# A change to a kernel

A Trainium2 kernel in raw Bass. Each change is traced through the code before it is run; then its result is given, and at the end why.

## The inputs

From the reference program:

~~~python
kernel_name = 'mk_recurrent_d1_jaxref_r8_2b962f'
~~~

The reference program's inputs, by name, type and shape:

~~~text
L0_attn_x: float32 [16, 256, 128]
L0_attn_wq: float32 [32, 4, 4]
L0_attn_wk: float32 [32, 4, 4]
L0_attn_wv: float32 [32, 4, 4]
L0_attn_wi: float32 [4, 384]
L0_attn_bi: float32 [4]
L0_attn_wf: float32 [4, 384]
L0_attn_bf: float32 [4]
L0_attn_ln_w: float32 [128]
L0_ffn_router_w: float32 [128, 8]
L0_ffn_router_b: float32 [8]
L0_ffn_w1: float32 [8, 128, 1024]
L0_ffn_b1: float32 [8, 1024]
L0_ffn_w2: float32 [8, 512, 128]
L0_ffn_b2: float32 [8, 128]
~~~

## The kernel

This version passes the check below. Parts that the changes do not touch are left out, as marked.

~~~python
from contextlib import ExitStack
import concourse.bass as bass
from concourse import mybir
F32 = mybir.dt.float32
F32R = mybir.dt.float32r
BF16 = mybir.dt.bfloat16
I32 = mybir.dt.int32
ALU = mybir.AluOpType
ACT = mybir.ActivationFunctionType
AX = mybir.AxisListType
P = 128
def mlstm_moe_block(nc, x, wq, wk, wv, wi, bi, wf, bf, ln_w, router_w, router_b, w1, b1, w2, b2, out):
    B, S, D = x.shape
    NTOK = B * S
    T = NTOK // P
    NH = bi.shape[0]
    DH = D // NH
    DA = DH + 1
    E = w1.shape[0]
    H2 = w1.shape[2]
    HID = H2 // 2
    HC = HID // P
    R = B * NH
    NBLK = T + E - 1
    WB = H2 + H2 // P
    NX = 4
    CH = 3
    DW = D + 1
    assert NBLK % CH == 0 and S == 2 * P and D == P and R == 64
    NCH = NBLK // CH
    XG = 4
    TG = T // XG
    LG = 2
    TL = T // LG
    BA = 14
    GROUPS = [(0, 4), (4, 4), (8, 3), (11, 3), (14, 2)]
    NG = len(GROUPS)
    GT = 8
    EPS_LN = 1e-5
    EPS_N = 1e-8
    GW = R - NH
    BIG = 3.0e38
    xs_dram = nc.dram_tensor("xs_sorted", (NBLK * P, DW), F32).ap()
    y_dram = nc.dram_tensor("y_tokens", (NTOK, D), F32).ap()
# ... lines 45 to 48 left out
    with ctx:
        def sb(name, shape, dt=F32):
            return ctx.enter_context(nc.sbuf_tensor(name, shape, dt))
        def sem(name):
            return ctx.enter_context(nc.semaphore(name))
        x_sb = sb("x_sb", [P, T, D])
        xw = sb("xw", [P, T, DW])
        xn = xw[:, :, 0:D]
        yg = xn
        xnT = sb("xnT", [P, NTOK])
        u_all = sb("u_all", [P, T, NH, DA])
        w1_sb = sb("w1_sb", [P, E, WB])
# ... lines 61 to 66 left out
        ident = sb("ident", [P, P])
# ... lines 68 to 70 left out
        zeros = sb("zeros", [P, S])
        block4 = sb("block4", [P, P])
        head_mask = sb("head_mask", [P, NH, DA])
        pick_f = sb("pick_f", [P, R])
        pick = sb("pick", [P, R], F32R)
        desc8 = sb("desc8", [P, E])
        blk_start = sb("blk_start", [P, NBLK])
        nat = sb("nat", [P, 3, 4])
        natbd = sb("natbd", [P, 3, P])
        wbd = sb("wbd", [P, 3, P])
        vmean = sb("vmean", [P, NH])
        wvk = sb("wvk", [P, 2, P])
        gates_raw = sb("gates_raw", [2 * NH, 3 * D])
        gates_w = sb("gates_w", [2 * NH, D])
        gate_cols = sb("gate_cols", [P, GW + P])
        gate_bias = sb("gate_bias", [1, 2 * R])
        rw_sb = sb("rw_sb", [P, E])
        rb_sb = sb("rb_sb", [P, E])
        gamma = sb("gamma", [P, D])
        b1_nat = sb("b1_nat", [E * H2 // P, P])
        b_parts = sb("b_parts", [P, E * D], BF16)
        stats = sb("stats", [P, T, 6])
        mv = sb("mv", [P, T, 2])
        NR = 64
        veps = sb("veps", [P, NR])
# ... lines 96 to 99 left out
        rstd = sb("rstd", [P, T])
        nmr = sb("nmr", [P, T])
        lg = sb("lg", [P, T, E])
        r1 = sb("r1", [P, T, E])
        rmax = sb("rmax", [P, T])
        oh = sb("oh", [P, E, T], BF16)
        cnt = sb("cnt", [P, E, T])
        csum = sb("csum", [P, E, T])
        pos3 = sb("pos3", [P, E, T])
# ... lines 109 to 126 left out
        gg = sb("gg", [R, S])
# ... lines 128 to 130 left out
        eo_row = sb("eo_row", [R, P])
        w_row = sb("w_row", [R, P])
        fl_row = sb("fl_row", [R, S])
# ... lines 134 to 136 left out
        kT = sb("kT", [P, 2, S])
        va = sb("va", [P, 2, 2, NH, DA])
        vw = sb("vw", [P, 2, NH, DA])
        kt = sb("kt", [P, 2, P])
# ... lines 141 to 154 left out
        bank = [ctx.enter_context(nc.psum_tensor(f"bank{i}", [P, 512], F32)) for i in range(8)]
        s_x = [sem(f"s_x{i}") for i in range(XG)]
        s_small = sem("s_small")
        s_const = sem("s_const")
        s_bp = sem("s_bp")
        s_xna = sem("s_xna")
        s_rs = sem("s_rs")
        s_ig = sem("s_ig")
        s_zero = sem("s_zero")
# ... lines 164 to 166 left out
        s_chain = sem("s_chain")
        s_nat = sem("s_nat")
        s_wT = sem("s_wT")
        s_wbd = sem("s_wbd")
# ... lines 171 to 174 left out
        s_lg = sem("s_lg")
        s_gp = sem("s_gp")
        s_oh = sem("s_oh")
        s_cnt = sem("s_cnt")
# ... lines 179 to 181 left out
        s_b1 = sem("s_b1")
        s_wc = sem("s_wc")
        s_wv = sem("s_wv")
        s_hg = sem("s_hg")
        s_abs = sem("s_abs")
# ... lines 187 to 189 left out
        s_mm = sem("s_mm")
        s_rows = sem("s_rows")
        s_tmp = sem("s_tmp")
        s_tm = sem("s_tm")
        s_qkp = sem("s_qkp")
        s_qke = sem("s_qke")
        s_vp = sem("s_vp")
        s_ve = sem("s_ve")
        s_ve2 = sem("s_ve2")
# ... lines 199 to 204 left out
        s_stp = sem("s_stp")
        s_st = sem("s_st")
        s_o = sem("s_o")
        s_oe = sem("s_oe")
        s_ones = sem("s_ones")
# ... lines 210 to 224 left out
        NSMALL = 12
        block = ctx.enter_context(nc.Block())
        @block.sync
        def _(sp):
            for i in range(XG):
                sp.dma_start(x_sb[:, i * TG:(i + 1) * TG, :], x_t[:, i * TG:(i + 1) * TG, :]).then_inc(s_x[i], 16)
            for e in range(E):
                sp.dma_start(w1_sb[:, e, 0:H2], w1[e]).then_inc(s_w1, 16)
            sp.dma_start(w2_sb[:, :].rearrange("p (e c d) -> p e c d", e=E, c=HC),
                         w2.rearrange("e (c p) d -> p e c d", p=P)).then_inc(s_w2, 16)
            sp.wait_ge(s_id, 3)
            sp.dma_start(xs_dram.rearrange("(n p) d -> p n d", p=P),
                         pad_row[:, :].unsqueeze(1).to_broadcast([P, NBLK, DW])).then_inc(s_fill, 16)
            sp.wait_ge(s_scat, 16 * T)
            for c in range(NCH):
                if c >= NX:
                    sp.wait_ge(s_xsp, (c - NX + 1) * CH)
                    sp.wait_ge(s_yst[c % NX], 16 * CH * (c // NX))
                sp.dma_start(xs_sb[:, c % NX, :, :],
                             xs_dram[c * CH * P:(c + 1) * CH * P, :].rearrange("(n p) d -> p n d", p=P)).then_inc(s_xs[c % NX], 16)
            for i in range(NX):
                sp.wait_ge(s_yst[i], 16 * CH * len(range(i, NCH, NX)))
            for g, (b0, nb) in enumerate(GROUPS):
                ts = slice(2 * b0, 2 * (b0 + nb))
                sp.dma_start(yg[:, ts, :], y_t[:, ts, :]).then_inc(s_yg[g], 16)
            for g, (b0, nb) in enumerate(GROUPS):
                ts = slice(2 * b0, 2 * (b0 + nb))
                sp.wait_ge(s_fin, g + 1)
                sp.dma_start(out_t[:, ts, :], yg[:, ts, :]).then_inc(s_out, 16)
            sp.wait_ge(s_out, 16 * NG)
        @block.gpsimd
        def _(pool):
# ... lines 257 to 282 left out
            pool.affine_select(out=pick_f[:, :], in_=pick_f[:, :], compare_op=ALU.not_equal, fill=1.0,
                               base=-R, pattern=[[-1, R]], channel_multiplier=1).then_inc(s_const, 1)
            pool.memset(ones_bf[:, :], 1.0).then_inc(s_const, 1)
            pool.memset(onesrow[:, :], 1.0).then_inc(s_const, 1)
            pool.iota(desc8[:, :], [[-1, E]], base=E, channel_multiplier=0,
                      allow_small_or_imprecise_dtypes=True).then_inc(s_const, 1)
            pool.iota(blk_start[:, :], [[P, NBLK]], base=0, channel_multiplier=0,
                      allow_small_or_imprecise_dtypes=True).then_inc(s_const, 1)
            pool.memset(va[:, :, :, :, DH:DA], 1.0).then_inc(s_ones, 1)
            pool.memset(qm[:, :, :, :], 0.0).then_inc(s_ones, 1)
            pool.wait_ge(s_small, 16 * NSMALL)
            pool.memset(b_parts[:, :], 0.0).then_inc(s_bp, 1)
            pool.wait_ge(s_bp, 1)
# ... lines 296 to 337 left out
        def _(act):
# ... lines 339 to 343 left out
            for n, v in enumerate((bf, bi)):
                act.dma_start(gate_bias[0:1, n * R:(n + 1) * R].rearrange("p (b h) -> p b h", h=NH),
                              v.partition_broadcast(B).unsqueeze(0)).then_inc(s_small, 16)
            act.dma_start(rb_sb[:, :], router_b.partition_broadcast(P)).then_inc(s_small, 16)
            act.dma_start(gamma[:, :], ln_w.partition_broadcast(P)).then_inc(s_small, 16)
            act.dma_start(b1_nat[:, :], b1.rearrange("e (c p) -> (e c) p", p=P)).then_inc(s_small, 16)
            act.dma_start(b_f, b2.rearrange("e d -> (e d)").unsqueeze(0)).then_inc(s_small, 16)
            for g in range(LG):
                act.wait_ge(s_rs, g + 1)
                for t in range(g * TL + 1, (g + 1) * TL, 2):
                    act.activation(xn[:, t, :], x_sb[:, t, :], ACT.Identity, scale=rstd[:, t:t + 1],
                                   bias=nmr[:, t:t + 1]).then_inc(s_xna, 1)
                    if t % 4 == 3 and t // 4 >= 1:
                        q = t // 4 - 1
                        act.wait_ge(s_xT, q + 1)
                        act.activation(xnT[:, q * 512:(q + 1) * 512], bank[q % 2][:, :], ACT.Copy).then_inc(s_xTe, 1)
            q = T // 4 - 1
            act.wait_ge(s_xT, q + 1)
            act.activation(xnT[:, q * 512:(q + 1) * 512], bank[q % 2][:, :], ACT.Copy).then_inc(s_xTe, 1)
            act.wait_ge(s_gp, 1)
            act.activation(ga[:, :], bank[6][0:R, 0:S], ACT.Abs).then_inc(s_abs, 1)
            act.wait_ge(s_abs, 1)
            act.activation(gb[:, :], ga[:, :], ACT.Exp, scale=-1.0).then_inc(s_u, 1)
            act.activation(ig[:, :], bank[6][R:2 * R, 0:S], ACT.Copy).then_inc(s_ig, 1)
            act.wait_ge(s_w, 1)
            act.activation(lf[:, :], gc[:, :], ACT.Ln).then_inc(s_ln, 1)
            act.wait_ge(s_mm, 2)
            act.activation(w_row[:, :], gg[:, 0:P], ACT.Exp, bias=nm[:, P - 1:P]).then_inc(s_rows, 1)
            act.activation(eo_row[:, :], mm[:, P:S], ACT.Exp, scale=-1.0, bias=mm[:, P - 1:P]).then_inc(s_rows, 1)
            act.activation(fl_row[:, :], ga[:, :], ACT.Exp, scale=-1.0).then_inc(s_rows, 1)
            def evac_qk(b):
                act.wait_ge(s_qkp, b + 1)
                if b >= 2:
                    act.wait_ge(s_o, b - 1)
                act.activation(kT[:, b % 2, :], bank[0][:, S:2 * S], ACT.Copy)
                for h in range(NH):
                    hs = slice(h * DH, (h + 1) * DH)
                    act.activation(qm[hs, b % 2, h, :], bank[0][hs, 0:S], ACT.Copy)
                act.activation(q1[:, b % 2, :], bank[0][:, P:S], ACT.Copy).then_inc(s_qke, 1)
            def decay(b):
                act.wait_ge(s_mb, b + 1)
                act.wait_ge(s_tm, 1)
                if b >= 2:
                    act.wait_ge(s_cm, 2 * (b - 1))
                for k in range(2):
                    for h in range(NH):
                        src = bank[2 + h // 2][:, (h % 2) * S + k * P:(h % 2) * S + (k + 1) * P]
                        last = act.activation(dm[:, b % 2, k, h, :], src, ACT.Exp,
                                              bias=tm[:, k, NH * b + h:NH * b + h + 1])
                    last.then_inc(s_dm, 1)
            def attention(b0, b1_):
                evac_qk(b0)
                decay(b0)
                for b in range(b0, b1_):
                    if b + 1 < b1_:
                        evac_qk(b + 1)
                        decay(b + 1)
# ... lines 401 to 403 left out
            def copy_w(j):
                e = act.value_load(bexp_i[0:1, j:j + 1], min_val=0, max_val=E - 1)
                if j >= 2:
                    act.wait_ge(s_uu, j - 1)
                act.activation(wc[:, j % 2, HID:WB], w1_sb[:, bass.ds(e, 1), HID:WB], ACT.Copy).then_inc(s_wc, 1)
            act.wait_ge(s_w1, 16 * E)
            act.wait_ge(s_b1, 1)
# ... lines 411 to 431 left out
        def _(dve):
            chain = [0]
            def link(ins):
                chain[0] += 1
                ins.then_inc(s_chain, 1)
                dve.wait_ge(s_chain, chain[0])
            def rsqrt(v, n):
                a, b, y, y2 = ra[:, 0:n], rb_[:, 0:n], ry[:, 0:n], ry2[:, 0:n]
                link(dve.tensor_scalar(a.bitcast(I32), v.bitcast(I32), 1, None, ALU.logical_shift_right))
                link(dve.tensor_scalar(y.bitcast(I32), a.bitcast(I32), -1.0, float(0x5F3759DF), ALU.mult, ALU.add))
                for _ in range(3):
                    link(dve.tensor_tensor(a, y, y, ALU.mult))
                    link(dve.scalar_tensor_tensor(b, a, -0.5, v, ALU.mult, ALU.mult))
                    link(dve.scalar_tensor_tensor(y2, b, 1.5, y, ALU.add, ALU.mult))
                    y, y2 = y2, y
                return y
            for g in range(LG):
                for t in range(g * TL, (g + 1) * TL):
                    if t % TG == 0:
                        dve.wait_ge(s_x[t // TG], 16)
                    last = dve.bn_stats(stats[:, t, :], x_sb[:, t, :])
                link(last)
# ... lines 454 to 456 left out
                gs = slice(g * TL, (g + 1) * TL)
                link(dve.tensor_scalar(veps[:, 0:TL], mv[:, gs, 1], EPS_LN, None, ALU.add))
                y = rsqrt(veps[:, 0:TL], TL)
                link(dve.tensor_copy(rstd[:, gs], y))
                dve.scalar_tensor_tensor(nmr[:, gs], mv[:, gs, 0], -1.0, rstd[:, gs], ALU.mult, ALU.mult).then_inc(s_rs, 1)
                dve.wait_ge(s_rs, g + 1)
                for t in range(g * TL, (g + 1) * TL, 2):
                    dve.tensor_scalar(xn[:, t, :], x_sb[:, t, :], rstd[:, t:t + 1], nmr[:, t:t + 1],
                                      ALU.mult, ALU.add).then_inc(s_xn, 1)
                if g == 0:
                    dve.wait_ge(s_small, 16 * NSMALL)
                    dve.wait_ge(s_const, 17)
                    for n in range(3):
                        dve.tensor_tensor(natbd[:, n, :].rearrange("p (g i) -> p g i", i=4),
                                          block4[:, :].rearrange("p (g i) -> p g i", i=4),
                                          nat[:, n, :].unsqueeze(1).to_broadcast([P, P // 4, 4]),
                                          ALU.mult).then_inc(s_nat, 1)
                    link(dve.tensor_tensor(gates_w[:, :], gates_raw[:, 0:D], gates_raw[:, D:2 * D], ALU.add))
                    dve.tensor_tensor(gates_raw[:, 0:D], gates_w[:, :], gates_raw[:, 2 * D:3 * D], ALU.add).then_inc(s_nat, 1)
                    dve.memset(gate_cols[:, :], 0.0).then_inc(s_chain, 1)
                    chain[0] += 1
                    dve.tensor_copy(pick[:, :], pick_f[:, :]).then_inc(s_nat, 1)
                    dve.tensor_scalar(gamma[:, :], gamma[:, :], 1.0, None, ALU.add).then_inc(s_chain, 1)
                    chain[0] += 1
                    dve.wait_ge(s_wT, 1)
                    link(dve.tensor_copy(wbd[:, :, :], bank[4][:, 0:3 * P].rearrange("p (n m) -> p n m", n=3)))
                    dve.tensor_copy(w1_sb[:, :, H2:WB], bank[5][:, 0:E * (WB - H2)].rearrange("p (e c) -> p e c", e=E)).then_inc(s_b1, 1)
                    link(dve.tensor_copy(gate_cols[:, GW + R:GW + R + NH], bank[4][:, 3 * P:3 * P + NH]))
                    link(dve.tensor_copy(gate_cols[:, GW:GW + NH], bank[4][:, 3 * P + NH:3 * P + 2 * NH]))
                    link(dve.tensor_scalar(wvk[:, 1, :], wbd[:, 1, :], float(DH) ** -0.5, None, ALU.mult))
                    link(dve.tensor_reduce(vmean[:, :], wbd[:, 2, :].rearrange("p (h d) -> p h d", h=NH), AX.X, ALU.add))
                    link(dve.tensor_scalar(vmean[:, :], vmean[:, :], -1.0 / DH, None, ALU.mult))
                    dve.tensor_tensor(wvk[:, 0, :].rearrange("p (h d) -> p h d", h=NH),
                                      wbd[:, 2, :].rearrange("p (h d) -> p h d", h=NH),
                                      vmean[:, :].unsqueeze(2).to_broadcast([P, NH, DH]), ALU.add).then_inc(s_wbd, 1)
            dve.wait_ge(s_lg, 1)
            link(dve.tensor_tensor(lg[:, :, :], bank[2][:, 0:T * E].rearrange("p (t e) -> p t e", e=E),
                                   rb_sb[:, :].unsqueeze(1).to_broadcast([P, T, E]), ALU.add))
            link(dve.tensor_reduce(rmax[:, :], lg[:, :, :], AX.X, ALU.max))
            link(dve.tensor_tensor(r1[:, :, :], lg[:, :, :], rmax[:, :].unsqueeze(2).to_broadcast([P, T, E]), ALU.is_equal))
            link(dve.tensor_tensor(lg[:, :, :], r1[:, :, :], desc8[:, :].unsqueeze(1).to_broadcast([P, T, E]), ALU.mult))
            link(dve.tensor_reduce(rmax[:, :], lg[:, :, :], AX.X, ALU.max))
            dve.tensor_tensor(oh[:, :, :].rearrange("p e t -> p t e"), rmax[:, :].unsqueeze(2).to_broadcast([P, T, E]),
                              desc8[:, :].unsqueeze(1).to_broadcast([P, T, E]), ALU.is_equal).then_inc(s_oh, 1)
            dve.wait_ge(s_u, 1)
            link(dve.tensor_scalar(gc[:, :], gb[:, :], 1.0, None, ALU.add))
            dve.scalar_tensor_tensor(gb[:, :], gc[:, :], -1.0, gb[:, :], ALU.add, ALU.subtract).then_inc(s_w, 1)
            dve.wait_ge(s_cnt, 1)
            link(dve.tensor_copy(cnt[:, :, :], bank[3][:, 0:E * T].rearrange("p (e t) -> p e t", e=E)))
            link(dve.tensor_copy(pos3[:, :, :], bank[3][:, E * T:2 * E * T].rearrange("p (e t) -> p e t", e=E)))
# ... lines 507 to 513 left out
            link(dve.tensor_tensor_scan(mm[:, :], gg[:, :], gg[:, :], -BIG, ALU.max, ALU.max))
            dve.tensor_tensor(ga[:, :], fsum[:, :], mm[:, :], ALU.add).then_inc(s_mm, 1)
            link(dve.tensor_scalar(nm[:, :], mm[:, :], -1.0, None, ALU.mult))
            link(dve.tensor_copy(nm2[0:R, :], nm[:, :]))
            dve.tensor_tensor(nm2[R:2 * R, :], nm[:, :], nm2[0:R, :].bitcast(F32), ALU.subtract).then_inc(s_mm, 1)
            dve.wait_ge(s_tmp, 1)
            dve.tensor_copy(tm[:, :, :], bank[7][:, 0:6 * R].rearrange("p (n r) -> p n r", n=6)).then_inc(s_tm, 1)
            dve.wait_ge(s_tm, 1)
            dve.wait_ge(s_ones, 2)
            dve.wait_ge(s_bp, 7)
            def routing(part):
# ... lines 525 to 549 left out
            def evac_v(b):
                dve.wait_ge(s_vp, b + 1)
                if b >= 2:
                    dve.wait_ge(s_o, b - 1)
                    dve.wait_ge(s_vw, b - 1)
                dve.tensor_copy(va[:, b % 2, :, :, 0:DH],
                                bank[1][:, :].rearrange("p (k h d) -> p k h d", k=2, d=DH)[:, :, 0:NH, :]).then_inc(s_ve, 1)
                dve.tensor_copy(kt[:, b % 2, :], bank[1][:, P:2 * P]).then_inc(s_ve2, 1)
            def scores(b):
                for k in range(2):
                    dve.wait_ge(s_sc, 2 * b + k + 1)
                    dve.wait_ge(s_dsel, 2 * b + k + 1)
                    if b >= 2:
                        dve.wait_ge(s_o, b - 1)
                    dve.tensor_tensor(cm[:, b % 2, k, :, :], dm[:, b % 2, k, :, :],
                                      bank[4 + k][:, :].rearrange("p (h s) -> p h s", h=NH), ALU.mult).then_inc(s_cm, 1)
            def state(b):
                dve.wait_ge(s_stp, b + 1)
                if b >= 2:
                    dve.wait_ge(s_o, b - 1)
                dve.tensor_tensor(st[:, b % 2, :, :], head_mask[:, :, :],
                                  bank[6][:, 0:NH * DA].rearrange("p (h d) -> p h d", h=NH), ALU.mult).then_inc(s_st, 1)
            def outputs(b):
                dve.wait_ge(s_o, b + 1)
                hd = "p (h d) -> p h d"
                n = NH * DA
                dve.tensor_copy(u_all[:, 2 * b, :, :], bank[7][:, 0:n].rearrange(hd, h=NH))
                link(dve.tensor_tensor(ot[:, :, :], bank[7][:, 2 * n:3 * n].rearrange(hd, h=NH),
                                       tm[:, 2, NH * b:NH * (b + 1)].unsqueeze(2).to_broadcast([P, NH, DA]), ALU.mult))
                dve.tensor_tensor(u_all[:, 2 * b + 1, :, :], ot[:, :, :], bank[7][:, n:2 * n].rearrange(hd, h=NH),
                                  ALU.add).then_inc(s_oe, 1)
            def attention(b0, b1_):
                evac_v(b0)
                for b in range(b0, b1_):
                    state(b)
                    scores(b)
                    if b + 1 < b1_:
                        evac_v(b + 1)
                    outputs(b)
                    if b in (0, 1, 2):
                        routing(b)
# ... lines 591 to 621 left out
            def finish(g):
                b0, nb = GROUPS[g]
                ts = slice(2 * b0, 2 * (b0 + nb))
                y = yg[:, ts, :]
                hd = "p t (h d) -> p t h d"
                dve.wait_ge(s_yg[g], 16)
                link(dve.tensor_tensor(y.rearrange(hd, h=NH), y.rearrange(hd, h=NH), u_all[:, ts, :, 0:DH], ALU.mult))
                dve.tensor_tensor(y, y, x_sb[:, ts, :], ALU.add).then_inc(s_fin, 1)
            attention(0, BA)
            def evac_xs(j):
                dve.wait_ge(s_xsp, j + 1)
                if j >= 2:
                    dve.wait_ge(s_h, j - 1)
                dve.tensor_copy(xsT[:, j % 2, :], bank[4][:, 0:P]).then_inc(s_xse, 1)
            def product(j):
                dve.wait_ge(s_th, j + 1)
                dve.wait_ge(s_h, j + 1)
                if j >= 2:
                    dve.wait_ge(s_yp, j - 1)
                for c in range(HC):
                    last = dve.scalar_tensor_tensor(uT[:, j % 2, c, :], bank[2 * (j % 2)][:, c * P:(c + 1) * P],
                                                    wc[:, j % 2, H2 + c:H2 + c + 1], sg[:, j % 2, c, :], ALU.add, ALU.mult)
                last.then_inc(s_uu, 1)
            def evac_y(j):
                dve.wait_ge(s_sy, j + 1)
                c = j // CH - 2
                if c >= 0 and j % CH == 0:
                    dve.wait_ge(s_yst[c % NX], 16 * CH * (c // NX + 1))
                dve.tensor_tensor(ys_sb[:, (j // CH) % 2, j % CH, :], sy[:, j % 2, :], bank[6 + j % 2][:, 0:D], ALU.mult).then_inc(s_ye, 1)
            def copy_w(j):
                e = dve.value_load(bexp_i[0:1, j:j + 1], min_val=0, max_val=E - 1)
                if j >= 2:
                    dve.wait_ge(s_h, j - 1)
                dve.tensor_copy(wc[:, j % 2, 0:HID], w1_sb[:, bass.ds(e, 1), 0:HID]).then_inc(s_wv, 1)
# ... lines 656 to 675 left out
        def _(pe):
            def transposes(q):
                pe.wait_ge(s_xn, 2 * (q + 1))
                pe.wait_ge(s_xna, 2 * (q + 1))
                if q >= 2:
                    pe.wait_ge(s_xTe, q - 1)
                for i in range(4):
                    last = pe.transpose(bank[q % 2][:, i * P:(i + 1) * P], xn[:, 4 * q + i, :], ident[:, :])
                last.then_inc(s_xT, 1)
            def logits(q):
                pe.wait_ge(s_xTe, q + 1)
                for t in range(4 * q, 4 * q + 4):
                    last = pe.matmul(bank[2][:, t * E:(t + 1) * E], xnT[:, t * P:(t + 1) * P], rw_sb[:, :],
                                     start=True, stop=True)
                if q == T // 4 - 1:
                    last.then_inc(s_lg, 1)
            def gates(b):
                pe.matmul(bank[6][:, 0:S], gate_cols[:, GW - NH * b:GW - NH * b + P], xnT[:, b * S:(b + 1) * S],
                          start=(b == 0), stop=False)
            pe.wait_ge(s_const, 17)
            for q in range(T // 4):
                transposes(q)
                if q == 0:
                    pe.wait_ge(s_nat, 5)
                    for n in range(3):
                        pe.transpose(bank[4][:, n * P:(n + 1) * P], natbd[:, n, :], ident[:, :])
                    pe.transpose(bank[4][:, 3 * P:3 * P + 2 * NH], gates_raw[:, 0:D], ident[0:2 * NH, 0:2 * NH])
                    pe.transpose(bank[5][:, 0:E * (WB - H2)], b1_nat[:, :], ident[0:E * (WB - H2), 0:E * (WB - H2)]).then_inc(s_wT, 1)
                if q >= 1:
                    logits(q - 1)
                if q == T // 8:
                    pe.wait_ge(s_wbd, 1)
# ... lines 708 to 714 left out
            gates(B - 1)
            pe.matmul(bank[6][:, 0:S], gate_bias[0:1, :], onesrow[0:1, :], start=False, stop=True).then_inc(s_gp, 1)
            pe.wait_ge(s_oh, 1)
            ohf = oh[:, :, :].rearrange("p e t -> p (e t)")
            pe.matmul(bank[3][:, 0:E * T], ones_bf[:, :], ohf, start=True, stop=True)
            pe.matmul(bank[3][:, E * T:2 * E * T], tril[:, :], ohf, start=True, stop=True).then_inc(s_cnt, 1)
            pe.wait_ge(s_mm, 2)
            pe.wait_ge(s_rows, 3)
            idr = ident[0:R, 0:R]
            for n, v in enumerate((gg[:, 0:P], gg[:, P:S], eo_row[:, :], w_row[:, :], fl_row[:, 0:P], fl_row[:, P:S])):
                last = pe.transpose(bank[7][:, n * R:(n + 1) * R], v, idr)
            last.then_inc(s_tmp, 1)
            def project(b):
                xb = xnT[:, b * S:(b + 1) * S]
                if b >= 1:
                    pe.wait_ge(s_qke, b)
                pe.matmul(bank[0][:, 0:S], wbd[:, 0, :], xb, start=True, stop=True)
                pe.matmul(bank[0][:, S:2 * S], wvk[:, 1, :], xb, start=True, stop=True).then_inc(s_qkp, 1)
                if b >= 1:
                    pe.wait_ge(s_ve2, b)
                wv_k = wvk[:, :, :].rearrange("p n m -> p (n m)")
                pe.matmul(bank[1][:, 0:2 * P], xnT[:, b * S:b * S + P], wv_k, start=True, stop=True)
                pe.matmul(bank[1][:, 2 * P:3 * P], xnT[:, b * S + P:(b + 1) * S], wvk[:, 0, :], start=True, stop=True).then_inc(s_vp, 1)
                if b >= 1:
                    pe.wait_ge(s_dm, 2 * b)
                for h in range(NH):
                    r = NH * b + h
                    last = pe.matmul(bank[2 + h // 2][:, (h % 2) * S:(h % 2 + 1) * S],
                                     pick[:, r:r + 1].to_broadcast([P, P]), nm2[:, :], start=True, stop=True)
                last.then_inc(s_mb, 1)
            def attention(b0, b1_):
                project(b0)
                for b in range(b0, b1_):
                    pe.wait_ge(s_qke, b + 1)
                    if b >= 1:
                        pe.wait_ge(s_cm, 2 * b)
                    for k in range(2):
                        pe.matmul(bank[4 + k][:, :], kT[:, b % 2, k * P:(k + 1) * P],
                                  qm[:, b % 2, :, k * P:(k + 1) * P], start=True, stop=True).then_inc(s_sc, 1)
                    pe.wait_ge(s_vw, b + 1)
                    pe.wait_ge(s_ve2, b + 1)
                    if b >= 1:
                        pe.wait_ge(s_st, b)
                    pe.matmul(bank[6][:, 0:NH * DA], kt[:, b % 2, :],
                              vw[:, b % 2, :, :].rearrange("p h d -> p (h d)"), start=True, stop=True).then_inc(s_stp, 1)
                    if b + 1 < b1_:
                        project(b + 1)
                    if b >= 1:
                        pe.wait_ge(s_oe, b)
                    n = NH * DA
                    for k in range(2):
                        pe.wait_ge(s_cm, 2 * b + k + 1)
                        for h in range(NH):
                            pe.matmul(bank[7][:, k * n + h * DA:k * n + (h + 1) * DA], cm[:, b % 2, k, h, :],
                                      va[:, b % 2, k, h, :], start=True, stop=True)
                    pe.wait_ge(s_st, b + 1)
                    pe.matmul(bank[7][:, 2 * n:3 * n], q1[:, b % 2, :],
                              st[:, b % 2, :, :].rearrange("p h d -> p (h d)"), start=True, stop=True).then_inc(s_o, 1)
            pe.wait_ge(s_tm, 1)
            attention(0, BA)
            def rowsT(j):
                if j % CH == 0:
                    pe.wait_ge(s_xs[j // CH % NX], 16 * (j // CH // NX + 1))
                if j >= 1:
                    pe.wait_ge(s_xse, j)
                pe.transpose(bank[4][:, 0:P], xs_sb[:, j // CH % NX, j % CH, 0:D], ident[:, :]).then_inc(s_xsp, 1)
# ... lines 781 to 793 left out
            def down(j, e):
                pe.wait_ge(s_uu, j + 1)
                if j >= 2:
                    pe.wait_ge(s_ye, j - 1)
                yb = bank[6 + j % 2][:, 0:D]
                pe.matmul(yb, ones_bf[0:65, :], b_parts[0:65, bass.ds(e * D, D)], start=True, stop=False)
                for c in range(HC):
                    last = pe.matmul(yb, uT[:, j % 2, c, :], w2_sb[:, bass.ds(e * (HC * D) + c * D, D)],
                                     start=False, stop=(c == HC - 1))
                last.then_inc(s_yp, 1)
# ... lines 804 to 815 left out
_INS = ["L0_attn_x", "L0_attn_wq", "L0_attn_wk", "L0_attn_wv", "L0_attn_wi", "L0_attn_bi", "L0_attn_wf", "L0_attn_bf",
        "L0_attn_ln_w", "L0_ffn_router_w", "L0_ffn_router_b", "L0_ffn_w1", "L0_ffn_b1", "L0_ffn_w2", "L0_ffn_b2"]
def kernel(**inputs):
# ... lines 819 to 824 left out
    for name in _INS:
        a = _np.ascontiguousarray(inputs[name])
        arrays[f"in_{name}"] = a
        args.append(nc.dram_tensor(f"in_{name}", a.shape, _mybir.dt.from_np(a.dtype), kind="ExternalInput").ap())
    shape = tuple(inputs["L0_attn_x"].shape)
    out = nc.dram_tensor("out_x", shape, _mybir.dt.float32, kind="ExternalOutput").ap()
# ... lines 831 to 834 left out
~~~

## The check

Each version is built for the chip and then run in the instruction-level simulator with its race detector on. The run must end, and the outputs must be finite and agree with the reference within bounds. A version can fail by a data race, a semaphore race, a deadlock, NaN or inf, wrong values, a read of memory that it has not written, or a refusal by the build. The simulator fills memory that was never written with NaN and refuses most reads of bytes that still belong to an earlier tile. The race detector takes semaphore waits and drains, with what follows from them, as order. Queue order serves between TensorE's matmuls and transposes, except in the row-tile case below; on another engine it does not order a compute instruction's write after an earlier compute instruction's read, whatever the distance. It also counts as data races, when nothing orders them, two engines on one PSUM bank and 32-partition quadrant, reads included; two matmuls from different row tiles of one tiling mode into one bank and quadrant; and two Pool instructions in which different Q7 cores both read or both write the same 16 partitions, the cores being counted from each operand's start partition. A wait on an engine's compute instruction covers its earlier compute instructions. Most reads of SBUF or PSUM bytes last written under another tensor's name are refused, padding included.

## Change 1, to the kernel above

~~~diff
--- before.py
+++ after.py
@@ -77,9 +77,10 @@
         blk_start = sb("blk_start", [P, NBLK])
         nat = sb("nat", [P, 3, 4])
         natbd = sb("natbd", [P, 3, P])
-        wbd = sb("wbd", [P, 3, P])
+        wqk = sb("wqk", [P, P])
+        wbd = sb("wbd", [P, P])
         vmean = sb("vmean", [P, NH])
-        wvk = sb("wvk", [P, 2, P])
+        wvc = sb("wvc", [P, P])
         gates_raw = sb("gates_raw", [2 * NH, 3 * D])
         gates_w = sb("gates_w", [2 * NH, D])
         gate_cols = sb("gate_cols", [P, GW + P])
@@ -134,10 +135,8 @@
         tm = sb("tm", [P, 6, R])
         qm = sb("qm", [P, 2, NH, S])
         q1 = sb("q1", [P, 2, P])
-        kT = sb("kT", [P, 2, S])
         va = sb("va", [P, 2, 2, NH, DA])
         vw = sb("vw", [P, 2, NH, DA])
-        kt = sb("kt", [P, 2, P])
         dm = sb("dm", [P, 2, 2, NH, P])
         cm = sb("cm", [P, 2, 2, NH, P])
         st = sb("st", [P, 2, NH, DA])
@@ -167,7 +166,6 @@
         s_chain = sem("s_chain")
         s_nat = sem("s_nat")
         s_wT = sem("s_wT")
-        s_wbd = sem("s_wbd")
         s_gw = sem("s_gw")
         s_xn = sem("s_xn")
         s_xT = sem("s_xT")
@@ -179,8 +177,8 @@
         s_pos = sem("s_pos")
         s_scat = sem("s_scat")
         s_bexp = sem("s_bexp")
-        s_b1 = sem("s_b1")
         s_wc = sem("s_wc")
+        s_prep = sem("s_prep")
         s_wv = sem("s_wv")
         s_hg = sem("s_hg")
         s_abs = sem("s_abs")
@@ -195,7 +193,6 @@
         s_qke = sem("s_qke")
         s_vp = sem("s_vp")
         s_ve = sem("s_ve")
-        s_ve2 = sem("s_ve2")
         s_vw = sem("s_vw")
         s_mb = sem("s_mb")
         s_dm = sem("s_dm")
@@ -228,6 +225,7 @@
         def _(sp):
             for i in range(XG):
                 sp.dma_start(x_sb[:, i * TG:(i + 1) * TG, :], x_t[:, i * TG:(i + 1) * TG, :]).then_inc(s_x[i], 16)
+            sp.wait_ge(s_small, 16 * NSMALL)
             for e in range(E):
                 sp.dma_start(w1_sb[:, e, 0:H2], w1[e]).then_inc(s_w1, 16)
             sp.dma_start(w2_sb[:, :].rearrange("p (e c d) -> p e c d", e=E, c=HC),
@@ -246,6 +244,8 @@
                 sp.wait_ge(s_yst[i], 16 * CH * len(range(i, NCH, NX)))
             for g, (b0, nb) in enumerate(GROUPS):
                 ts = slice(2 * b0, 2 * (b0 + nb))
+                if b0 + nb > BA:
+                    sp.wait_ge(s_stp, b0 + nb)
                 sp.dma_start(yg[:, ts, :], y_t[:, ts, :]).then_inc(s_yg[g], 16)
             for g, (b0, nb) in enumerate(GROUPS):
                 ts = slice(2 * b0, 2 * (b0 + nb))
@@ -288,6 +288,18 @@
                       allow_small_or_imprecise_dtypes=True).then_inc(s_const, 1)
             pool.iota(blk_start[:, :], [[P, NBLK]], base=0, channel_multiplier=0,
                       allow_small_or_imprecise_dtypes=True).then_inc(s_const, 1)
+            pool.wait_ge(s_const, 17)
+            pool.wait_ge(s_small, 16 * NSMALL)
+            for n in range(3):
+                pool.tensor_tensor(natbd[:, n, :].rearrange("p (g i) -> p g i", i=4),
+                                   block4[:, :].rearrange("p (g i) -> p g i", i=4),
+                                   nat[:, n, :].unsqueeze(1).to_broadcast([P, P // 4, 4]), ALU.mult).then_inc(s_nat, 1)
+            pool.tensor_tensor(gates_w[:, :], gates_raw[:, 0:D], gates_raw[:, D:2 * D], ALU.add).then_inc(s_nat, 1)
+            pool.wait_ge(s_nat, 4)
+            pool.tensor_tensor(gates_raw[:, 0:D], gates_w[:, :], gates_raw[:, 2 * D:3 * D], ALU.add).then_inc(s_nat, 1)
+            pool.memset(gate_cols[:, :], 0.0).then_inc(s_prep, 1)
+            pool.tensor_copy(pick[:, :], pick_f[:, :]).then_inc(s_prep, 1)
+            pool.tensor_scalar(gamma[:, :], gamma[:, :], 1.0, None, ALU.add).then_inc(s_prep, 1)
             pool.memset(va[:, :, :, :, DH:DA], 1.0).then_inc(s_ones, 1)
             pool.memset(qm[:, :, :, :], 0.0).then_inc(s_ones, 1)
             pool.wait_ge(s_small, 16 * NSMALL)
@@ -348,6 +360,9 @@
             act.dma_start(gamma[:, :], ln_w.partition_broadcast(P)).then_inc(s_small, 16)
             act.dma_start(b1_nat[:, :], b1.rearrange("e (c p) -> (e c) p", p=P)).then_inc(s_small, 16)
             act.dma_start(b_f, b2.rearrange("e d -> (e d)").unsqueeze(0)).then_inc(s_small, 16)
+            act.wait_ge(s_zero, 1)
+            act.activation(w_row[:, :], zeros[0:R, 0:P], ACT.Exp).then_inc(s_abs, 1)
+            act.wait_ge(s_abs, 1)
             for g in range(LG):
                 act.wait_ge(s_rs, g + 1)
                 for t in range(g * TL + 1, (g + 1) * TL, 2):
@@ -362,7 +377,7 @@
             act.activation(xnT[:, q * 512:(q + 1) * 512], bank[q % 2][:, :], ACT.Copy).then_inc(s_xTe, 1)
             act.wait_ge(s_gp, 1)
             act.activation(ga[:, :], bank[6][0:R, 0:S], ACT.Abs).then_inc(s_abs, 1)
-            act.wait_ge(s_abs, 1)
+            act.wait_ge(s_abs, 2)
             act.activation(gb[:, :], ga[:, :], ACT.Exp, scale=-1.0).then_inc(s_u, 1)
             act.activation(ig[:, :], bank[6][R:2 * R, 0:S], ACT.Copy).then_inc(s_ig, 1)
             act.wait_ge(s_w, 1)
@@ -375,7 +390,6 @@
                 act.wait_ge(s_qkp, b + 1)
                 if b >= 2:
                     act.wait_ge(s_o, b - 1)
-                act.activation(kT[:, b % 2, :], bank[0][:, S:2 * S], ACT.Copy)
                 for h in range(NH):
                     hs = slice(h * DH, (h + 1) * DH)
                     act.activation(qm[hs, b % 2, h, :], bank[0][hs, 0:S], ACT.Copy)
@@ -407,7 +421,7 @@
                     act.wait_ge(s_uu, j - 1)
                 act.activation(wc[:, j % 2, HID:WB], w1_sb[:, bass.ds(e, 1), HID:WB], ACT.Copy).then_inc(s_wc, 1)
             act.wait_ge(s_w1, 16 * E)
-            act.wait_ge(s_b1, 1)
+            act.wait_ge(s_rs, LG)
             act.wait_ge(s_bexp, 1)
             copy_w(0)
             for j in range(NBLK + 1):
@@ -431,79 +445,80 @@
         @block.vector
         def _(dve):
             chain = [0]
-            def link(ins):
+            def link(ins, fill=None):
                 chain[0] += 1
                 ins.then_inc(s_chain, 1)
+                if fill:
+                    nxt = next(fill, None)
+                    if nxt is not None:
+                        chain[0] += 1
+                        nxt.then_inc(s_chain, 1)
                 dve.wait_ge(s_chain, chain[0])
-            def rsqrt(v, n):
+            def rsqrt(v, n, fill=None):
                 a, b, y, y2 = ra[:, 0:n], rb_[:, 0:n], ry[:, 0:n], ry2[:, 0:n]
-                link(dve.tensor_scalar(a.bitcast(I32), v.bitcast(I32), 1, None, ALU.logical_shift_right))
-                link(dve.tensor_scalar(y.bitcast(I32), a.bitcast(I32), -1.0, float(0x5F3759DF), ALU.mult, ALU.add))
+                link(dve.tensor_scalar(a.bitcast(I32), v.bitcast(I32), 1, None, ALU.logical_shift_right), fill)
+                link(dve.tensor_scalar(y.bitcast(I32), a.bitcast(I32), -1.0, float(0x5F3759DF), ALU.mult, ALU.add), fill)
                 for _ in range(3):
-                    link(dve.tensor_tensor(a, y, y, ALU.mult))
-                    link(dve.scalar_tensor_tensor(b, a, -0.5, v, ALU.mult, ALU.mult))
-                    link(dve.scalar_tensor_tensor(y2, b, 1.5, y, ALU.add, ALU.mult))
+                    link(dve.tensor_tensor(a, y, y, ALU.mult), fill)
+                    link(dve.scalar_tensor_tensor(b, a, -0.5, v, ALU.mult, ALU.mult), fill)
+                    link(dve.scalar_tensor_tensor(y2, b, 1.5, y, ALU.add, ALU.mult), fill)
                     y, y2 = y2, y
                 return y
-            for g in range(LG):
+            def tile_stats(g):
                 for t in range(g * TL, (g + 1) * TL):
                     if t % TG == 0:
                         dve.wait_ge(s_x[t // TG], 16)
-                    last = dve.bn_stats(stats[:, t, :], x_sb[:, t, :])
-                link(last)
+                    yield dve.bn_stats(stats[:, t, :], x_sb[:, t, :])
+            def weights():
+                dve.wait_ge(s_wT, 1)
+                dve.wait_ge(s_prep, 3)
+                yield dve.tensor_scalar(wqk[:, :], bank[4][:, 0:P], float(DH) ** -0.5, None, ALU.mult)
+                yield dve.tensor_copy(wbd[:, :], bank[4][:, P:2 * P])
+                yield dve.tensor_copy(gate_cols[:, GW + R:GW + R + NH], bank[4][:, 2 * P:2 * P + NH])
+                yield dve.tensor_copy(gate_cols[:, GW:GW + NH], bank[4][:, 2 * P + NH:2 * P + 2 * NH])
+                yield dve.tensor_reduce(vmean[:, :], wbd[:, :].rearrange("p (h d) -> p h d", h=NH), AX.X, ALU.add)
+                yield dve.tensor_scalar(vmean[:, :], vmean[:, :], -1.0 / DH, None, ALU.mult)
+                yield dve.tensor_tensor(wvc[:, :].rearrange("p (h d) -> p h d", h=NH),
+                                        wbd[:, :].rearrange("p (h d) -> p h d", h=NH),
+                                        vmean[:, :].unsqueeze(2).to_broadcast([P, NH, DH]), ALU.add)
+                yield dve.tensor_copy(w1_sb[:, :, H2:WB], bank[5][:, 0:E * (WB - H2)].rearrange("p (e c) -> p e c", e=E))
+            for ins in tile_stats(0):
+                last = ins
+            link(last)
+            for g in range(LG):
                 for t in range(g * TL, (g + 1) * TL):
                     last = dve.bn_aggr(mv[:, t, :], stats[:, t, :])
                 link(last)
+                fill = tile_stats(g + 1) if g + 1 < LG else weights()
                 gs = slice(g * TL, (g + 1) * TL)
-                link(dve.tensor_scalar(veps[:, 0:TL], mv[:, gs, 1], EPS_LN, None, ALU.add))
-                y = rsqrt(veps[:, 0:TL], TL)
-                link(dve.tensor_copy(rstd[:, gs], y))
+                link(dve.tensor_scalar(veps[:, 0:TL], mv[:, gs, 1], EPS_LN, None, ALU.add), fill)
+                y = rsqrt(veps[:, 0:TL], TL, fill)
+                link(dve.tensor_copy(rstd[:, gs], y), fill)
                 dve.scalar_tensor_tensor(nmr[:, gs], mv[:, gs, 0], -1.0, rstd[:, gs], ALU.mult, ALU.mult).then_inc(s_rs, 1)
                 dve.wait_ge(s_rs, g + 1)
                 for t in range(g * TL, (g + 1) * TL, 2):
                     dve.tensor_scalar(xn[:, t, :], x_sb[:, t, :], rstd[:, t:t + 1], nmr[:, t:t + 1],
                                       ALU.mult, ALU.add).then_inc(s_xn, 1)
-                if g == 0:
-                    dve.wait_ge(s_small, 16 * NSMALL)
-                    dve.wait_ge(s_const, 17)
-                    for n in range(3):
-                        dve.tensor_tensor(natbd[:, n, :].rearrange("p (g i) -> p g i", i=4),
-                                          block4[:, :].rearrange("p (g i) -> p g i", i=4),
-                                          nat[:, n, :].unsqueeze(1).to_broadcast([P, P // 4, 4]),
-                                          ALU.mult).then_inc(s_nat, 1)
-                    link(dve.tensor_tensor(gates_w[:, :], gates_raw[:, 0:D], gates_raw[:, D:2 * D], ALU.add))
-                    dve.tensor_tensor(gates_raw[:, 0:D], gates_w[:, :], gates_raw[:, 2 * D:3 * D], ALU.add).then_inc(s_nat, 1)
-                    dve.memset(gate_cols[:, :], 0.0).then_inc(s_chain, 1)
-                    chain[0] += 1
-                    dve.tensor_copy(pick[:, :], pick_f[:, :]).then_inc(s_nat, 1)
-                    dve.tensor_scalar(gamma[:, :], gamma[:, :], 1.0, None, ALU.add).then_inc(s_chain, 1)
-                    chain[0] += 1
-                    dve.wait_ge(s_wT, 1)
-                    link(dve.tensor_copy(wbd[:, :, :], bank[4][:, 0:3 * P].rearrange("p (n m) -> p n m", n=3)))
-                    dve.tensor_copy(w1_sb[:, :, H2:WB], bank[5][:, 0:E * (WB - H2)].rearrange("p (e c) -> p e c", e=E)).then_inc(s_b1, 1)
-                    link(dve.tensor_copy(gate_cols[:, GW + R:GW + R + NH], bank[4][:, 3 * P:3 * P + NH]))
-                    link(dve.tensor_copy(gate_cols[:, GW:GW + NH], bank[4][:, 3 * P + NH:3 * P + 2 * NH]))
-                    link(dve.tensor_scalar(wvk[:, 1, :], wbd[:, 1, :], float(DH) ** -0.5, None, ALU.mult))
-                    link(dve.tensor_reduce(vmean[:, :], wbd[:, 2, :].rearrange("p (h d) -> p h d", h=NH), AX.X, ALU.add))
-                    link(dve.tensor_scalar(vmean[:, :], vmean[:, :], -1.0 / DH, None, ALU.mult))
-                    dve.tensor_tensor(wvk[:, 0, :].rearrange("p (h d) -> p h d", h=NH),
-                                      wbd[:, 2, :].rearrange("p (h d) -> p h d", h=NH),
-                                      vmean[:, :].unsqueeze(2).to_broadcast([P, NH, DH]), ALU.add).then_inc(s_wbd, 1)
-            dve.wait_ge(s_lg, 1)
-            link(dve.tensor_tensor(lg[:, :, :], bank[2][:, 0:T * E].rearrange("p (t e) -> p t e", e=E),
-                                   rb_sb[:, :].unsqueeze(1).to_broadcast([P, T, E]), ALU.add))
-            link(dve.tensor_reduce(rmax[:, :], lg[:, :, :], AX.X, ALU.max))
-            link(dve.tensor_tensor(r1[:, :, :], lg[:, :, :], rmax[:, :].unsqueeze(2).to_broadcast([P, T, E]), ALU.is_equal))
-            link(dve.tensor_tensor(lg[:, :, :], r1[:, :, :], desc8[:, :].unsqueeze(1).to_broadcast([P, T, E]), ALU.mult))
-            link(dve.tensor_reduce(rmax[:, :], lg[:, :, :], AX.X, ALU.max))
-            dve.tensor_tensor(oh[:, :, :].rearrange("p e t -> p t e"), rmax[:, :].unsqueeze(2).to_broadcast([P, T, E]),
-                              desc8[:, :].unsqueeze(1).to_broadcast([P, T, E]), ALU.is_equal).then_inc(s_oh, 1)
+                for ins in fill:
+                    link(ins)
+            def route():
+                dve.wait_ge(s_lg, 1)
+                yield dve.tensor_tensor(lg[:, :, :], bank[2][:, 0:T * E].rearrange("p (t e) -> p t e", e=E),
+                                        rb_sb[:, :].unsqueeze(1).to_broadcast([P, T, E]), ALU.add)
+                yield dve.tensor_reduce(rmax[:, :], lg[:, :, :], AX.X, ALU.max)
+                yield dve.tensor_tensor(r1[:, :, :], lg[:, :, :], rmax[:, :].unsqueeze(2).to_broadcast([P, T, E]), ALU.is_equal)
+                yield dve.tensor_tensor(lg[:, :, :], r1[:, :, :], desc8[:, :].unsqueeze(1).to_broadcast([P, T, E]), ALU.mult)
+                yield dve.tensor_reduce(rmax[:, :], lg[:, :, :], AX.X, ALU.max)
+            router = route()
+            for _ in range(2):
+                link(next(router))
             dve.wait_ge(s_u, 1)
             link(dve.tensor_scalar(gc[:, :], gb[:, :], 1.0, None, ALU.add))
             dve.scalar_tensor_tensor(gb[:, :], gc[:, :], -1.0, gb[:, :], ALU.add, ALU.subtract).then_inc(s_w, 1)
-            dve.wait_ge(s_cnt, 1)
-            link(dve.tensor_copy(cnt[:, :, :], bank[3][:, 0:E * T].rearrange("p (e t) -> p e t", e=E)))
-            link(dve.tensor_copy(pos3[:, :, :], bank[3][:, E * T:2 * E * T].rearrange("p (e t) -> p e t", e=E)))
+            for ins in router:
+                link(ins)
+            dve.tensor_tensor(oh[:, :, :].rearrange("p e t -> p t e"), rmax[:, :].unsqueeze(2).to_broadcast([P, T, E]),
+                              desc8[:, :].unsqueeze(1).to_broadcast([P, T, E]), ALU.is_equal).then_inc(s_oh, 1)
             dve.wait_ge(s_ln, 1)
             dve.wait_ge(s_w, 1)
             link(dve.tensor_tensor(gc[:, :], gb[:, :], lf[:, :], ALU.subtract))
@@ -516,6 +531,9 @@
             link(dve.tensor_scalar(nm[:, :], mm[:, :], -1.0, None, ALU.mult))
             link(dve.tensor_copy(nm2[0:R, :], nm[:, :]))
             dve.tensor_tensor(nm2[R:2 * R, :], nm[:, :], nm2[0:R, :].bitcast(F32), ALU.subtract).then_inc(s_mm, 1)
+            dve.wait_ge(s_cnt, 1)
+            link(dve.tensor_copy(cnt[:, :, :], bank[3][:, 0:E * T].rearrange("p (e t) -> p e t", e=E)))
+            link(dve.tensor_copy(pos3[:, :, :], bank[3][:, E * T:2 * E * T].rearrange("p (e t) -> p e t", e=E)))
             dve.wait_ge(s_tmp, 1)
             dve.tensor_copy(tm[:, :, :], bank[7][:, 0:6 * R].rearrange("p (n r) -> p n r", n=6)).then_inc(s_tm, 1)
             dve.wait_ge(s_tm, 1)
@@ -553,8 +571,7 @@
                     dve.wait_ge(s_o, b - 1)
                     dve.wait_ge(s_vw, b - 1)
                 dve.tensor_copy(va[:, b % 2, :, :, 0:DH],
-                                bank[1][:, :].rearrange("p (k h d) -> p k h d", k=2, d=DH)[:, :, 0:NH, :]).then_inc(s_ve, 1)
-                dve.tensor_copy(kt[:, b % 2, :], bank[1][:, P:2 * P]).then_inc(s_ve2, 1)
+                                bank[1][:, 0:2 * P].rearrange("p (k h d) -> p k h d", k=2, d=DH)).then_inc(s_ve, 1)
             def scores(b):
                 for k in range(2):
                     dve.wait_ge(s_sc, 2 * b + k + 1)
@@ -693,18 +710,18 @@
                 pe.matmul(bank[6][:, 0:S], gate_cols[:, GW - NH * b:GW - NH * b + P], xnT[:, b * S:(b + 1) * S],
                           start=(b == 0), stop=False)
             pe.wait_ge(s_const, 17)
+            pe.wait_ge(s_small, 16 * NSMALL)
+            pe.wait_ge(s_nat, 5)
+            pe.matmul(bank[4][:, 0:P], natbd[:, 0, :], natbd[:, 1, :], start=True, stop=True)
+            pe.transpose(bank[4][:, P:2 * P], natbd[:, 2, :], ident[:, :])
+            pe.transpose(bank[4][:, 2 * P:2 * P + 2 * NH], gates_raw[:, 0:D], ident[0:2 * NH, 0:2 * NH])
+            pe.transpose(bank[5][:, 0:E * (WB - H2)], b1_nat[:, :], ident[0:E * (WB - H2), 0:E * (WB - H2)]).then_inc(s_wT, 1)
             for q in range(T // 4):
                 transposes(q)
-                if q == 0:
-                    pe.wait_ge(s_nat, 5)
-                    for n in range(3):
-                        pe.transpose(bank[4][:, n * P:(n + 1) * P], natbd[:, n, :], ident[:, :])
-                    pe.transpose(bank[4][:, 3 * P:3 * P + 2 * NH], gates_raw[:, 0:D], ident[0:2 * NH, 0:2 * NH])
-                    pe.transpose(bank[5][:, 0:E * (WB - H2)], b1_nat[:, :], ident[0:E * (WB - H2), 0:E * (WB - H2)]).then_inc(s_wT, 1)
                 if q >= 1:
                     logits(q - 1)
                 if q == T // 8:
-                    pe.wait_ge(s_wbd, 1)
+                    pe.wait_ge(s_rs, LG)
                     for b in range(2 * q):
                         gates(b)
                 elif q > T // 8:
@@ -718,23 +735,25 @@
             ohf = oh[:, :, :].rearrange("p e t -> p (e t)")
             pe.matmul(bank[3][:, 0:E * T], ones_bf[:, :], ohf, start=True, stop=True)
             pe.matmul(bank[3][:, E * T:2 * E * T], tril[:, :], ohf, start=True, stop=True).then_inc(s_cnt, 1)
-            pe.wait_ge(s_mm, 2)
-            pe.wait_ge(s_rows, 3)
-            idr = ident[0:R, 0:R]
-            for n, v in enumerate((gg[:, 0:P], gg[:, P:S], eo_row[:, :], w_row[:, :], fl_row[:, 0:P], fl_row[:, P:S])):
-                last = pe.transpose(bank[7][:, n * R:(n + 1) * R], v, idr)
-            last.then_inc(s_tmp, 1)
             def project(b):
                 xb = xnT[:, b * S:(b + 1) * S]
                 if b >= 1:
                     pe.wait_ge(s_qke, b)
-                pe.matmul(bank[0][:, 0:S], wbd[:, 0, :], xb, start=True, stop=True)
-                pe.matmul(bank[0][:, S:2 * S], wvk[:, 1, :], xb, start=True, stop=True).then_inc(s_qkp, 1)
+                pe.matmul(bank[0][:, 0:S], wqk[:, :], xb, start=True, stop=True).then_inc(s_qkp, 1)
                 if b >= 1:
-                    pe.wait_ge(s_ve2, b)
-                wv_k = wvk[:, :, :].rearrange("p n m -> p (n m)")
-                pe.matmul(bank[1][:, 0:2 * P], xnT[:, b * S:b * S + P], wv_k, start=True, stop=True)
-                pe.matmul(bank[1][:, 2 * P:3 * P], xnT[:, b * S + P:(b + 1) * S], wvk[:, 0, :], start=True, stop=True).then_inc(s_vp, 1)
+                    pe.wait_ge(s_ve, b)
+                for k in range(2):
+                    last = pe.matmul(bank[1][:, k * P:(k + 1) * P], xnT[:, b * S + k * P:b * S + (k + 1) * P], wvc[:, :],
+                                     start=True, stop=True)
+                last.then_inc(s_vp, 1)
+                if b == 0:
+                    pe.wait_ge(s_mm, 2)
+                    pe.wait_ge(s_rows, 3)
+                    idr = ident[0:R, 0:R]
+                    for n, v in enumerate((gg[:, 0:P], gg[:, P:S], eo_row[:, :], w_row[:, :], fl_row[:, 0:P], fl_row[:, P:S])):
+                        last = pe.transpose(bank[7][:, n * R:(n + 1) * R], v, idr)
+                    last.then_inc(s_tmp, 1)
+                    pe.wait_ge(s_tm, 1)
                 if b >= 1:
                     pe.wait_ge(s_dm, 2 * b)
                 for h in range(NH):
@@ -749,13 +768,12 @@
                     if b >= 1:
                         pe.wait_ge(s_cm, 2 * b)
                     for k in range(2):
-                        pe.matmul(bank[4 + k][:, :], kT[:, b % 2, k * P:(k + 1) * P],
+                        pe.matmul(bank[4 + k][:, :], xnT[:, b * S + k * P:b * S + (k + 1) * P],
                                   qm[:, b % 2, :, k * P:(k + 1) * P], start=True, stop=True).then_inc(s_sc, 1)
                     pe.wait_ge(s_vw, b + 1)
-                    pe.wait_ge(s_ve2, b + 1)
                     if b >= 1:
                         pe.wait_ge(s_st, b)
-                    pe.matmul(bank[6][:, 0:NH * DA], kt[:, b % 2, :],
+                    pe.matmul(bank[6][:, 0:NH * DA], xn[:, 2 * b, :],
                               vw[:, b % 2, :, :].rearrange("p h d -> p (h d)"), start=True, stop=True).then_inc(s_stp, 1)
                     if b + 1 < b1_:
                         project(b + 1)
@@ -770,7 +788,7 @@
                     pe.wait_ge(s_st, b + 1)
                     pe.matmul(bank[7][:, 2 * n:3 * n], q1[:, b % 2, :],
                               st[:, b % 2, :, :].rearrange("p h d -> p (h d)"), start=True, stop=True).then_inc(s_o, 1)
-            pe.wait_ge(s_tm, 1)
+            pe.wait_ge(s_ones, 2)
             attention(0, BA)
             def rowsT(j):
                 if j % CH == 0:
~~~

### Trace

1. The diff, in order.
- Allocations: `wqk`, `wbd` and `wvc` of [P,P] replace the 3-slot `wbd` and `wvk`; `kT` and `kt` go. Semaphores: `s_wbd`, `s_b1` and `s_ve2` go, `s_prep` comes.
- sync: `s_small` wait before the w1 loads; `s_stp` wait before a late `yg` load.
- gpsimd: builds `natbd`, `gates_w`, `gates_raw`, `gate_cols`, `pick` and `gamma`.
- scalar: dummy Exp into `w_row`; `s_abs` now reaches 2; `kT` copy gone; `s_rs` replaces `s_b1`.
- vector: `link` takes a `fill`; `tile_stats`, `weights` and `route` are generators; the `cnt`/`pos3` copies move after `s_mm`; `evac_v` is narrower.
- tensor: weight products come first; `project` is folded; row transposes sit in `project(0)`; scores read `xnT`, state reads `xn`.

2. Sizes. GROUPS covers 16 batches, so B=16, T=32, NH=4, DH=32, TL=16, TG=8. SBUF use shrinks by 4.5 KiB per partition, so space is no issue.

3. Pool block. Are its inputs ready? It waits `s_const` 17 and `s_small` 16*12, so `block4`, `pick_f`, `nat`, `gates_raw` and `gamma` are in place. `s_nat` runs 1, 2, 3 (natbd), 4 (gates_w); the wait for 4 comes before `gates_raw[:, 0:D]` is rewritten, which settles both the read of `gates_w` and the write after read; then 5. All operands start at partition 0, so each Q7 core keeps its own partitions. Nothing is in PSUM, as the Trainium skill's GPSIMD page requires. `s_prep` reaches 3. Some `s_const` producers are in left-out lines; the printed ones all precede the new wait.

4. Vector fill, g=0. Links with fill: veps 1, shifts 2, Newton 9, copy 1, total 13. `tile_stats(1)` gives t=16..28 there, and 29..31 come through `for ins in fill: link(ins)`. Each link counts both instructions before `dve.wait_ge(s_chain, chain[0])`. At t=16 and 24 the generator waits `s_x[2]` and `s_x[3]`. `bn_aggr` for g=1 follows all of them. Closed.

5. Vector fill, g=1. `weights()` yields 8 instructions over 13 links. Is each dependence covered, given that the Trainium skill's VectorE page says DRAIN does not make a same-engine read-after-write safe? Only one fill goes in per link, and its link waits for it before the next: `wbd` is complete before the reduce, the reduce before the scaling, the scaling before `wvc`. The partner instructions touch `mv`, `veps`, `ra`, `rb_`, `ry` and `ry2`, which are disjoint. All eight have been waited for before the second `nmr` instruction, so `s_rs`>=2 implies `gate_cols`, `wqk`, `wvc` and the `w1_sb` tail.

6. Readers of those. PE waits `s_rs` LG at q=4 before any `gates`; ACT waits it before `copy_w`. `gate_cols` memset precedes DVE's copies through `s_prep` 3. `pick` reaches PE through `s_prep` -> DVE -> `s_tm`, awaited in `project(0)`. `rb_sb` and `desc8` on DVE are covered because Pool waited for `s_small` and `s_const` before `s_prep`.

7. Startup cycle? DVE at g=1 waits `s_wT`; PE issues that group first, needing only `s_const`, `s_small` and `s_nat`. Pool needs only constants and ACT's DMAs, which ACT issues before `act.wait_ge(s_zero, 1)`. SP's `s_small` wait follows its x loads. The `s_zero` producer is left out. No printed edge leads back.

8. ACT dummy. `w_row` gets exp(0)=1, `s_abs` 1 is awaited; later Abs makes 2 and the wait says 2. The real `w_row` write comes later on ACT, after that wait. Clean.

9. Algebra. `matmul(natbd0, natbd1)` gives N0ᵀN1, scaled by DH^-0.5. `bank[0]` = wqkᵀx = s·N1ᵀN0x. Score = x_kᵀ·mask_h(s·N1ᵀN0x_q). N0 and N1 are 4x4 block diagonal inside 32-wide heads, so the mask commutes and this equals the old kᵀq. State: mask(Xᵀvw) read by `q1`=s·N1ᵀN0x gives s·x_qᵀN0ᵀN1Xᵀvw, the old value. Old `kt` covered tokens b*S..b*S+P, which is tile 2b, matching `xn[:, 2 * b, :]`. `wbd` comes from columns P:2P (N2ᵀ); gate columns begin at 2P in the same order.

10. `evac_v`: 256 columns as k=2, h=4, d=32; k=1 starts at P, where `project` writes. The shapes agree with `va[..., 0:DH]`.

11. Early `project(0)`. Does bank 0 or 1 still hold an unread transpose? q=6 uses bank 0, q=7 bank 1. PE waited `s_oh`, which follows `s_lg`, raised only after `logits(7)` with `s_xTe` 8. Both are evacuated. Bank 7 transposes follow `s_mm` 2 and `s_rows` 3. Banks 2 and 3 are then overwritten by the `pick` matmuls: DVE's `lg`, `cnt` and `pos3` reads precede `s_tm`, awaited just before. Bank 6 state(0) follows `s_rows` 3, hence ACT's Abs and `ig` reads. Banks 4 and 5 scores follow `s_tm`, hence the `weights` reads.

12. `qm` writes by ACT against Pool's memset: PE waits `s_ones` 2 before `project(0)`, whose `s_qkp` releases ACT. Ordered.

13. Middle deadlock check. DVE: two router links, `s_u` (ACT after `s_gp`, issued by PE before its `s_oh` wait), `s_w`, the rest of the router, `oh`, `s_ln`, `s_mm` 2, `s_cnt` (PE after `s_oh`), `s_tmp` (PE after `s_mm`, `s_rows`), `s_tm`. Every wait has an earlier supplier. In `route`, each yield is linked, so `rmax` and `lg` rewrites are ordered. A few left-out lines lie between; no DVE reader of `cnt` is printed.

14. Steady state b=5. `project(5)` waits `s_qke` 5 for bank 0 and `s_ve` 5 for bank 1, both readers' final reads. Scores need `s_qke` 6; `xnT` has no later writer. `qm` slot 1 is rewritten for b=5 only after `s_o` 4, i.e. after batch 3. `vw` is still guarded by `s_vw`.

15. `xn` now lives longer, and `yg` is the same memory. Can SP's load overwrite a tile before the state matmul? Groups ending at 4, 8, 11, 14: all `s_yst` waits follow expert outputs whose PE work is issued after `attention(0, BA)`, and the skill says matmuls complete in program order. Group (14,2): 16>14, so SP waits `s_stp` 16, the last state matmul, before loading tiles 28..31. That load is last in the loop, so groups 0..3 are already issued and cannot starve `finish`. Batches 14 and 15 on PE need nothing from `yg` in printed lines.

16. Weighing. No fault stands. The riskiest new access is PE's read of `xn[:, 2 * b, :]` against SP's load into `yg`, closed by `sp.wait_ge(s_stp, b0 + nb)`; next is the early bank 2/3 reuse, closed by `pe.wait_ge(s_tm, 1)` in `project(0)`. The remainder of risk lies in left-out lines. The forecast is a pass.

Verdict before the run: it passes the check (chance of passing: 86 in 100).

### Result

The version passed the check.

## Why change 1 passed

A near version failed with a data race:

~~~text
RaceCondition: Single-core race (core 0)
WRITE(xw) without proper synchronization with prior op READ(xw) which is PE instruction #915, but this WRITE is only synchronized with PE instructions through #905. The current op is SDMA packets on HWDGE queue of SP (qSPDynamicHW) engines 0,1,2,3,4,5,6,7,8,9,10,11,12,13,14,15 (#31 on engine 0).
Prior Instruction I-6902 :  PE Matmult wait:S[s_st]>=14 out=[dt.float32@bank6_set:[[512, 128], [1, 132]]] in=[dt.float32@vw_set:[[264, 128], [1, 132]], dt.float32@xw_set+3612:[[4128, 128], [1, 128]]] start_tensor_calc=True stop_tensor_calc=True tile_size=(128, 128) tile_position=(0, 0)  update:S[s_stp]++1
[cut]
~~~

From that version to this one:

~~~diff
--- before.py
+++ after.py
@@ -245,4 +245,6 @@
             for g, (b0, nb) in enumerate(GROUPS):
                 ts = slice(2 * b0, 2 * (b0 + nb))
+                if b0 + nb > BA:
+                    sp.wait_ge(s_stp, b0 + nb)
                 sp.dma_start(yg[:, ts, :], y_t[:, ts, :]).then_inc(s_yg[g], 16)
             for g, (b0, nb) in enumerate(GROUPS):
~~~

The change makes the state matmul read `xn[:, 2 * b, :]` in place of the removed `kt`. `xn` and `yg` are the same bytes of `xw`, so this read extends the life of `xn` up to SP's `sp.dma_start(yg[:, ts, :], y_t[:, ts, :])`.

For the groups ending at 14 or below, the `s_yst` waits already order the load. They depend on expert work that PE issues after `attention(0, BA)`. The group (14, 2) loads tiles 28 to 31, and batches 14 and 15 are past `BA`. Its loads are ordered by `if b0 + nb > BA:` with `sp.wait_ge(s_stp, b0 + nb)`, which waits for 16.

The near version lacks only those two lines. Its message names the pair. The write to `xw` is a DMA on SP's queue. The earlier read is PE #915, a matmul into `bank6` that updates `s_stp` and reads `xw_set+3612`. Since DW is 129, 3612 is tile 28, the tile that batch 14 reads. SP was ordered only with PE instructions through #905.

The deciding rule comes from the check and the message: a write needs a semaphore order after an earlier read on another engine. The simulator pass settles nothing about the chip.

The trace in hindsight. The forecast was right. Step 15 decided it: it found that `xn` shares memory with `yg`, and that the last group waits for `s_stp` 16. The near version's message confirms that risk at tile 28.

Step 2 is false where it says "SBUF use shrinks by 4.5 KiB per partition". `wbd`, `wvk`, `kT` and `kt` held 1536 + 1024 + 2048 + 1024 = 5632 bytes, and the new `wqk`, `wbd` and `wvc` take 1536, so the drop is 4096 bytes, 4 KiB. The verdict is unaffected.

Steps 3, 7, 13 and 15 rested partly on left-out lines: some `s_const` producers, the `s_zero` producer, a few vector lines, and the PE code for batches 14 and 15. The pass settles those doubts for the simulator only.

To carry over. When a change makes a matmul read a buffer directly in place of a copy, find every alias of that buffer and check that each later DMA write waits for the last such read of the tiles it overwrites, including the batches that run after the main loop.
